# A change to a kernel

A Trainium2 kernel in Tile. Each change is traced through the code before it is run; then its result is given, and at the end why.

## The inputs

From the reference program:

~~~python
kernel_name = 'mk_seq_postln_d1_jaxref_r8_93a8d7'
~~~

The reference program's inputs, by name, type and shape:

~~~text
L0_attn_hidden_states: float32 [2, 512, 512]
L0_attn_Wq: float32 [512, 4096]
L0_attn_bq: float32 [4096]
L0_attn_Wk: float32 [512, 1024]
L0_attn_bk: float32 [1024]
L0_attn_Wv: float32 [512, 1024]
L0_attn_bv: float32 [1024]
L0_attn_Wo: float32 [4096, 512]
L0_attn_bo: float32 [512]
L0_ffn_W_base: float32 [512, 512]
L0_ffn_b_base: float32 [512]
L0_ffn_lora_A: float32 [16, 8, 512]
L0_ffn_lora_B: float32 [16, 512, 8]
L0_ffn_router_W: float32 [16, 512]
L0_ffn_router_b: float32 [16]
L0_ffn_domain_prior: float32 [16]
L0_ffn_active: int32 [4]
~~~

## The kernel

This version passes the check below. Lines that stand in the diff are not repeated here, as marked.

~~~python
from contextlib import ExitStack
import concourse.bass as bass
import concourse.tile as tile
from concourse import mybir
from concourse.bass import ds, ts
from concourse.masks import make_identity
from concourse._compat import with_exitstack
F32 = mybir.dt.float32
I32 = mybir.dt.int32
AF = mybir.ActivationFunctionType
ALU = mybir.AluOpType
AX = mybir.AxisListType
P = 128
H = 32
G = 8
R = H // G
D = 128
HALF = D // 2
THETA = 10000.0
MASKED = -3.0e38
LN_EPS = 1e-5
PRIOR_EPS = 1e-12
SCALING = 2.0
@with_exitstack
def postln_layer_kernel(
    ctx: ExitStack,
    tc: tile.TileContext,
    x: bass.AP,
    Wq: bass.AP,
    bq: bass.AP,
    Wk: bass.AP,
    bk: bass.AP,
    Wv: bass.AP,
    bv: bass.AP,
    Wo: bass.AP,
    bo: bass.AP,
    W_base: bass.AP,
    b_base: bass.AP,
    lora_A: bass.AP,
    lora_B: bass.AP,
    router_W: bass.AP,
    router_b: bass.AP,
    domain_prior: bass.AP,
    active: bass.AP,
    rope: bass.AP,
    out: bass.AP,
):
    nc = tc.nc
    B, S, HID = x.shape
    NT = B * S // P
    TPB = S // P
    KC = HID // P
    E_TOT, RK, _ = lora_A.shape
    O = W_base.shape[0]
    OC = O // P
    EA = active.shape[0]
    EAR = EA * RK
    NU = G * B
    BJ = O // P
    BLK = 32
    QB = P // BLK
    UNIT = S // BLK
    VG = 2
    VN = VG * D
    SCALE = 1.0 / float(D) ** 0.5
    xf = x.flatten_outer_dims()
    outf = out.flatten_outer_dims()
    const = ctx.enter_context(tc.tile_pool(name="const", bufs=1))
    wow = ctx.enter_context(tc.tile_pool(name="wow", bufs=2))
    work = ctx.enter_context(tc.tile_pool(name="work", bufs=2))
    small = ctx.enter_context(tc.tile_pool(name="small", bufs=8))
# ... lines 72 to 84 stand in the diff
    ident = const.tile([P, P], F32, name="ident")
    maskw = const.tile([P, S], F32, name="maskw")
    eps_sb = const.tile([P, 1], F32, name="eps_sb")
    zt = [const.tile([P, QB, TPB - 1 + par, QB, BLK], F32, name=f"zt_{par}") for par in range(2)]
    proj_stack = ExitStack()
    proj = proj_stack.enter_context(tc.tile_pool(name="proj", bufs=1))
    wts = proj_stack.enter_context(tc.tile_pool(name="wts", bufs=2))
    xT = proj.tile([P, KC, B * S], F32, name="xT")
    xs = proj.tile([P, B, 4, KC // 2, S // 2], F32, name="xs")
    setup_stack = ExitStack()
    setup = setup_stack.enter_context(tc.tile_pool(name="setup", bufs=1))
    wqk = {}
    wos = {}
    wvs = {}
    def load_k(g):
# ... lines 100 to 121 stand in the diff
    make_identity(nc, ident)
    nc.gpsimd.memset(maskw, 0.0)
    tri = setup.tile([P, QB, BLK], F32, name="tri")
    nc.gpsimd.memset(tri, 0.0)
    nc.gpsimd.affine_select(
        out=tri, in_=tri, pattern=[[-BLK, QB], [-1, BLK]], compare_op=ALU.is_ge,
        fill=MASKED, base=0, channel_multiplier=1,
    )
    for r in range(QB):
        nc.gpsimd.tensor_copy(maskw[ts(r, BLK), S - BLK :], tri[ts(r, BLK), r, :])
    nc.gpsimd.memset(eps_sb, LN_EPS)
    for z in zt:
        nc.gpsimd.memset(z, 0.0)
    bqk = setup.tile([H + G, D], F32, name="bqk")
    nc.scalar.dma_start(out=bqk[:H, :], in_=bq.rearrange("(h d) -> h d", d=D))
    nc.scalar.dma_start(out=bqk[H:, :], in_=bk.rearrange("(h d) -> h d", d=D))
# ... lines 138 to 154 stand in the diff
    act_p = setup.tile([P, EA], I32, name="act_p")
    act2 = active.rearrange("(a o) -> a o", o=1)
    nc.gpsimd.dma_start(out=act_e, in_=act2)
    for a in range(EA):
        nc.gpsimd.dma_start(out=act_er[ts(a, RK), :], in_=active[a : a + 1].partition_broadcast(RK))
    nc.gpsimd.dma_start(out=act_p, in_=active.partition_broadcast(P))
    lane = setup.tile([P, 1], I32, name="lane")
    nc.gpsimd.iota(lane, pattern=[[0, 1]], base=0, channel_multiplier=1)
    a_act = setup.tile([EAR, HID], F32, name="a_act")
    r_act = setup.tile([EA, HID], F32, name="r_act")
    rb_act = setup.tile([EA, 1], F32, name="rb_act")
    pr_act = setup.tile([EA, 1], F32, name="pr_act")
    b_act = setup.tile([P, EA, BJ * RK], F32, name="b_act")
    def gather_experts():
        def non_negative(idx, n, m, name):
            lift = setup.tile([n, m], I32, name=f"lift_{name}")
            nc.vector.tensor_scalar(lift, idx, 0.0, float(E_TOT), ALU.is_lt, ALU.mult)
            full = setup.tile([n, m], I32, name=f"full_{name}")
            nc.vector.tensor_tensor(full, idx, lift, ALU.add)
            return full
        full_e = non_negative(act_e, EA, 1, "e")
        full_er = non_negative(act_er, EAR, 1, "er")
        full_p = non_negative(act_p, P, EA, "p")
        rank = setup.tile([EAR, 1], I32, name="rank")
        nc.vector.tensor_single_scalar(rank, lane[:EAR, :], RK - 1, op=ALU.bitwise_and)
        idx_a = setup.tile([EAR, 1], I32, name="idx_a")
        row_a = setup.tile([EAR, 1], I32, name="row_a")
        nc.vector.tensor_scalar(row_a, full_er, float(RK), None, ALU.mult)
        nc.vector.tensor_tensor(idx_a, row_a, rank, ALU.add)
        row_b = setup.tile([P, EA], I32, name="row_b")
        nc.vector.tensor_scalar(row_b, full_p, float(P), None, ALU.mult)
        idx_b = setup.tile([P, EA], I32, name="idx_b")
        nc.vector.tensor_tensor(idx_b, row_b, lane.to_broadcast([P, EA]), ALU.add)
        def gather(dst, src, idx):
            nc.gpsimd.indirect_dma_start(
                out=dst, out_offset=None, in_=src,
                in_offset=bass.IndirectOffsetOnAxis(ap=idx, axis=0),
            )
        gather(a_act, lora_A.rearrange("e r n -> (e r) n"), idx_a)
        gather(r_act, router_W, full_e)
        gather(rb_act, router_b.rearrange("(e o) -> e o", o=1), full_e)
        gather(pr_act, domain_prior.rearrange("(e o) -> e o", o=1), full_e)
        for a in range(EA):
            gather(b_act[:, a, :], lora_B.rearrange("e (p j) r -> (e p) (j r)", j=BJ), idx_b[:, a : a + 1])
    def transpose_token_tile(dst, src, pool, tag, copy):
        tp = pool.tile([P, KC, P], F32, tag=tag, name="tp")
        for c in range(KC):
            nc.tensor.transpose(tp[:, c, :], src[:, ts(c, P)], ident)
        copy(dst, tp)
# ... lines 204 to 221 stand in the diff
    pr = {}
    def prior_weights(step):
        if step == 0:
            pr_eps = setup.tile([EA, 1], F32, name="pr_eps")
            nc.vector.tensor_scalar(pr_eps, pr_act, PRIOR_EPS, None, ALU.add)
            pr["lp"] = setup.tile([EA, 1], F32, name="lp")
            nc.scalar.activation(pr["lp"], pr_eps, AF.Ln)
        elif step == 1:
            lpb = setup.tile([EA, 1], F32, name="lpb")
            nc.vector.tensor_tensor(lpb, pr["lp"], rb_act, ALU.add)
            ones = setup.tile([EA, P], F32, name="ones")
            nc.vector.memset(ones, 1.0)
# ... lines 234 to 240 stand in the diff
    qT = {}
    v_sb = {}
    ropes = {}
    psq = {}
    sc = {}
    nmax = {}
    ptile = {}
    rden = {}
    db = {}
    pT = {}
    psc = {}
    ctxT = {}
    pwo = {}
    def unit(u):
        return u // B, u % B
    parts = [(u, i) for u in range(NU) for i in ((2, 3, 0, 1) if u == NU - 1 else range(TPB))]
    def v_mm(gg, t, c, pool, tag):
# ... lines 258 to 267 stand in the diff
        nc.tensor.matmul(
            psq[key], lhsT=wt[:, c, cols], rhs=xT[:, c, ts(b, S)], start=(c == 0), stop=(c == KC - 1))
    def rope_step(key, bias_col, part, dst):
        q = psq[key]
# ... lines 272 to 278 stand in the diff
        elif part == 1:
            nc.vector.scalar_tensor_tensor(
                t2[lo, :], q[hi, :], b_ap[hi, :], rope_sb[hi, 1, :], ALU.add, ALU.mult)
        else:
            nc.vector.scalar_tensor_tensor(
                t2[hi, :], q[lo, :], b_ap[lo, :], rope_sb[lo, 1, :], ALU.add, ALU.mult)
            nc.gpsimd.tensor_tensor(
                dst, t1[:].rearrange("p (n s) -> p n s", s=BLK), t2[:].rearrange("p (n s) -> p n s", s=BLK), ALU.add)
    def k_mm(u, c):
        g, b = unit(u)
        proj_mm(("k", u), ps_k, "k", wqk["k", g], slice(0, D), b, c)
    def k_rope(u, part):
        if part == 0:
            kT[u] = work.tile([P, UNIT, BLK], F32, tag="kT", name=f"kT_{u}")
        rope_step(("k", u), H + unit(u)[0], part, kT[u])
    CH = KC // 2
    TH = S // 2
    ws = {}
    halves = {}
    def x_sums(b):
        bl = [[xT[:, CH * k : CH * (k + 1), b * S + a * TH : b * S + (a + 1) * TH] for a in range(2)] for k in range(2)]
        t1, t2, t3, t4 = (xs[:, b, k] for k in range(4))
        nc.vector.tensor_tensor(t1, bl[0][1], bl[0][0], ALU.subtract)
        nc.vector.tensor_tensor(t2, bl[1][1], t1, ALU.subtract)
# ... lines 303 to 316 stand in the diff
                ps, lhsT=wt[:, c, :], rhs=xt[:, c, :], start=start and c == 0, stop=c == CH - 1,
                skip_group_check=True)
    def q_products(u, k, step):
        g, b = unit(u)
# ... lines 321 to 342 stand in the diff
    def q_sum(u, k, step):
        key = u, k
# ... lines 345 to 351 stand in the diff
            nc.scalar.copy(psq["q", u, 2 * k + 1][:, :TH], z["qx"])
        else:
            nc.vector.tensor_tensor(psq["q", u, 2 * k][:, TH:], z["qy"], z["u2"], ALU.add)
    def q_rope(u, r, part):
        if r == 1 and part == 0:
            qT[u] = work.tile([P, UNIT, R, BLK], F32, tag="qT", name=f"qT_{u}")
        rope_step(("q", u, r), unit(u)[0] * R + r, part, qT[u][:, :, r, :])
    def width(s):
        p, n = divmod(s, QB)
        return p, n, (parts[p][1] * QB + n + 1) * BLK
    def score(s):
        p, n, w = width(s)
        u, i = parts[p]
        sc[s] = ps_sc.tile([P, S], F32, tag="sc", name="sc")
        nc.tensor.matmul(
            sc[s][:, :w], lhsT=qT[u][:, i * QB + n].rearrange("p r s -> p (r s)"),
            rhs=kT[u][:].rearrange("p n s -> p (n s)")[:, :w], start=True, stop=True)
    def masked_max(s):
        w = width(s)[2]
        nmax[s] = small.tile([P, 1], F32, tag="nmax", name="nmax")
        nc.vector.tensor_tensor_reduce(
            sc[s][:, :w], sc[s][:, :w], maskw[:, S - w :], -SCALE, -MASKED, ALU.add, ALU.min, nmax[s])
    def exponentials(s):
        w = width(s)[2]
        ptile[s] = work.tile([P, S], F32, tag="p", name=f"p_{s}", bufs=4)
        rden[s] = small.tile([P, 1], F32, tag="den", name="den")
        nc.scalar.activation(
            ptile[s][:, :w], sc[s][:, :w], AF.Exp, bias=nmax[s], scale=-1.0, accum_out=rden[s])
    def reciprocals(s):
        nc.vector.reciprocal(rden[s], rden[s])
    def normalise(s):
        w = width(s)[2]
        nc.scalar.activation(ptile[s][:, :w], ptile[s][:, :w], AF.Copy, scale=rden[s])
    def blocks_transposed(s):
        p, n, w = width(s)
        i = parts[p][1]
        z, last = zt[i % 2], TPB - 2 + i % 2
        if i:
            nc.vector.transpose(
                z[:, :, last - i : last, n, :].rearrange("p q j s -> p j q s"), ptile[s][:, : i * P])
        nc.vector.transpose(z[:, : n + 1, last, n, :], ptile[s][:, i * P : w])
    def blocks_out(p):
        i = parts[p][1]
        z, last = zt[i % 2], TPB - 2 + i % 2
        db[p] = dram.tile([QB, BLK, R, (i + 1) * P], F32, tag=f"db{i}", name=f"db_{p}")
        for r in range(R):
            nc.sync.dma_start(
                out=db[p][:, :, r, :].rearrange("q t x -> t q x"),
                in_=z[ts(r, BLK), :, last - i : last + 1].rearrange("t q j n s -> t q (j n s)"))
    def blocks_in(p):
        i = parts[p][1]
        pT[p] = work.tile([P, R, (TPB - 1 + i % 2) * P], F32, tag=f"pT{i % 2}", name=f"pT_{p}", bufs=1)
        nc.sync.dma_start(out=pT[p][:, :, : (i + 1) * P], in_=db[p][:].rearrange("q t r x -> (q t) r x"))
    def weigh(p, j):
        u, i = parts[p]
        g, b = unit(u)
        if j == 0:
            psc[p] = ps_ctx.tile([P, R, P], F32, tag="ctx", name="pc")
        nc.tensor.matmul(
# ... lines 411 to 424 stand in the diff
        nc.vector.tensor_tensor(x_sb[:, t, :], pwo[p], x_sb[:, t, :], ALU.add)
    class Norm:
        def __init__(self, pool, n, name):
            self.mv = pool.tile([P, n, 2], F32, name=f"mv_{name}")
            self.rstd = pool.tile([P, n], F32, name=f"rstd_{name}")
            self.pool = pool
        def stats(self, i, src):
            st = self.pool.tile([P, 6], F32, tag="st", name="st", bufs=2)
            nc.vector.bn_stats(st, src)
            nc.vector.bn_aggr(self.mv[:, i, :], st)
        def root(self, lo, hi):
            nc.scalar.activation(self.rstd[:, lo:hi], self.mv[:, lo:hi, 1], AF.Sqrt, bias=eps_sb)
            nc.vector.reciprocal(self.rstd[:, lo:hi], self.rstd[:, lo:hi])
        def apply(self, i, src):
            nc.vector.tensor_scalar(
                src, src, self.mv[:, i, 0:1], self.rstd[:, i : i + 1], ALU.subtract, ALU.mult)
    class Ffn:
        def __init__(self, name, tiles, pool):
            self.name, self.pool, self.n = name, pool, len(tiles)
            self.where = tiles
            self.tiles = [x_sb[:, t, :] for t in tiles]
            self.norm1 = Norm(pool, self.n, f"a{name}")
            self.norm2 = Norm(pool, self.n, f"f{name}")
            self.xT, self.py, self.y = {}, {}, {}
        def own(self, shape, name):
            return self.pool.tile(shape, F32, name=f"{name}_{self.name}")
        def centre(self, i):
            self.norm1.apply(i, self.tiles[i])
        def transpose(self, i, pool, tag):
            self.xT[i] = self.pool.tile([P, KC, P], F32, tag=f"x1T{self.where[i] % TPB}", name=f"x1T_{self.where[i]}")
            transpose_token_tile(self.xT[i], self.tiles[i], pool, tag, nc.scalar.copy)
        def route(self, i):
            if i == 0:
                self.zl = ps_k.tile([P, self.n, EAR + EA], F32, tag="k", name="zl")
            for c in range(KC):
                nc.tensor.matmul(
                    self.zl[:, i, :], lhsT=self.xT[i][:, c, :], rhs=arT[:, c, :],
                    start=(c == 0), stop=(c == KC - 1))
        def logits(self):
            n = self.n
            self.lg = self.own([P, n, EA], "lg")
            lp_all = lp_bc.unsqueeze(1).to_broadcast([P, n, EA])
            nc.vector.tensor_tensor(self.lg, self.zl[:, :, EAR:], lp_all, ALU.add)
            nmx = self.own([P, n], "nmx")
            nc.vector.tensor_reduce(nmx, self.lg, AX.X, ALU.max, negate=True)
            nc.vector.tensor_tensor(
                self.lg, self.lg, nmx.unsqueeze(2).to_broadcast([P, n, EA]), ALU.add)
        def alphas(self):
            n = self.n
            al = self.own([P, n, EA], "al")
            nc.scalar.activation(al, self.lg, AF.Exp)
            sm = self.own([P, n], "sm")
            nc.vector.tensor_reduce(sm, al, AX.X, ALU.add)
            nc.vector.reciprocal(sm, sm)
            nc.vector.tensor_scalar(sm, sm, SCALING, None, ALU.mult)
            nc.vector.tensor_tensor(al, al, sm.unsqueeze(2).to_broadcast([P, n, EA]), ALU.mult)
            self.zs = self.own([P, n, EA, RK], "zs")
            for i in range(n):
                nc.vector.tensor_tensor(
                    self.zs[:, i],
                    self.zl[:, i, :EAR].rearrange("p (a r) -> p a r", r=RK),
                    al[:, i, :].unsqueeze(2).to_broadcast([P, EA, RK]),
                    ALU.mult,
                )
        def low_rank(self):
            self.zT = self.own([EAR + 1, self.n, P], "zT")
            nc.gpsimd.memset(self.zT[EAR:, :, :], 1.0)
            tz = ps_k.tile([EAR, self.n, P], F32, tag="k", name="tz")
            for i in range(self.n):
                nc.tensor.transpose(tz[:, i, :], self.zs[:, i].rearrange("p a r -> p (a r)"), ident)
            nc.vector.tensor_copy(self.zT[:EAR], tz)
        def base(self, i, c, pool, tag):
            if c == 0:
                self.py[i] = pool.tile([P, O], F32, tag=tag, name="py")
            nc.tensor.matmul(
                self.py[i], lhsT=self.xT[i][:, c, :], rhs=wbT[:, c, :], start=(c == 0), stop=False)
        def finish(self, i):
            nc.tensor.matmul(self.py[i], lhsT=self.zT[:, i, :], rhs=bmT, start=False, stop=True)
            t = self.where[i]
            self.y[i] = self.pool.tile([P, O], F32, tag=f"y{t % TPB}", name=f"y_{t}")
            nc.vector.tensor_tensor(self.y[i], self.py[i], self.tiles[i], ALU.add)
            self.norm2.stats(i, self.y[i])
        def store(self, i):
            self.norm2.apply(i, self.y[i])
            nc.sync.dma_start(out=outf[ts(self.where[i], P), :], in_=self.y[i])
    NP = len(parts)
# ... lines 511 to 562 stand in the diff
        gv, tv = divmod(2 * (uk - 3) + (l >= 11), NT)
        gv += 1
        new_v = 0 < gv < G // VG and l in (7, 8, 11, 12) and (gv > 1 or tv >= 3)
# ... lines 566 to 581 stand in the diff
            masked_max(T - 1)
            exponentials(T - 1)
        if 0 <= T - 2 < T_END:
            reciprocals(T - 2)
        if 0 <= T - 4 < T_END:
            blocks_transposed(T - 4)
            if (T - 4) % QB == QB - 1:
                blocks_out((T - 4) // QB)
        if T % QB == 1 and 0 <= T // QB - 2 < NP:
# ... lines 591 to 623 stand in the diff
    setup_stack.close()
    T_PROJ = T_END - 19
    for T in range(T_SETUP, T_PROJ):
        slot(T)
    proj_stack.close()
    ffn_pool = ctx.enter_context(tc.tile_pool(name="ffn", bufs=1))
    wb_sb = ffn_pool.tile([P, OC, HID], F32, name="wb_sb")
    nc.sync.dma_start(out=wb_sb, in_=W_base.rearrange("(c p) n -> p c n", p=P))
    wbT = ffn_pool.tile([P, KC, O], F32, name="wbT")
    order = [i for u, i in parts if u == NU - 1]
    f0 = Ffn("0", list(range(TPB)), ffn_pool)
    fa = Ffn("1a", [TPB + i for i in order[:2]], ffn_pool)
    fb = Ffn("1b", [TPB + i for i in order[2:]], ffn_pool)
    E = T_END
# ... lines 638 to 667 stand in the diff
    for k in range(2):
        fb.centre(k)
    for k in range(2):
        for c in range(KC):
            fa.base(k, c, ps_sc, "sc")
    f0.norm2.root(0, TPB)
# ... lines 674 to 680 stand in the diff
    fb.logits()
    fb.alphas()
    fb.base(0, 0, ps_q, "qx")
    for k in range(2):
        fa.finish(k)
    for c in range(1, KC):
        fb.base(0, c, ps_q, "qx")
    fa.norm2.root(0, 2)
    for k in range(2):
        fa.store(k)
    fb.low_rank()
    fb.base(1, 0, ps_q, "qy")
    fb.finish(0)
    for c in range(1, KC):
        fb.base(1, c, ps_q, "qy")
    fb.norm2.root(0, 1)
    fb.store(0)
    fb.finish(1)
    fb.norm2.root(1, 2)
    fb.store(1)
_INS = [
    'L0_attn_hidden_states', 'L0_attn_Wq', 'L0_attn_bq', 'L0_attn_Wk', 'L0_attn_bk', 'L0_attn_Wv',
    'L0_attn_bv', 'L0_attn_Wo', 'L0_attn_bo', 'L0_ffn_W_base', 'L0_ffn_b_base', 'L0_ffn_lora_A',
    'L0_ffn_lora_B', 'L0_ffn_router_W', 'L0_ffn_router_b', 'L0_ffn_domain_prior', 'L0_ffn_active',
]
_OUTS = [((2, 512, 512), 'float32')]
def _rope_tables(S):
    import numpy as np
    half = np.arange(HALF, dtype=np.float32) / np.float32(HALF)
    inv_freq = np.float32(1.0) / np.float32(THETA) ** half
    ang = (np.arange(S, dtype=np.float32)[None, :] * inv_freq[:, None]).astype(np.float32)
    cos = np.cos(ang.astype(np.float64))
    sin = np.sin(ang.astype(np.float64))
    c = np.concatenate([cos, cos])
    s = np.concatenate([sin, -sin])
    q = 1.0 / np.sqrt(D)
    return np.ascontiguousarray(np.stack([c * q, s * q, c, s], axis=1).astype(np.float32))
def kernel(**inputs):
    import numpy as _np
    import concourse.bacc as _bacc
    import concourse.tile as _tile
    from concourse import mybir as _mybir
    from concourse.bass_utils import run_bass_kernel_spmd as _run
    nc = _bacc.Bacc("TRN2", target_bir_lowering=False, num_devices=1)
    arrays, args = {}, []
    given = [(name, _np.ascontiguousarray(inputs[name])) for name in _INS]
    given.append(("rope_tables", _rope_tables(_OUTS[0][0][1])))
    for name, a in given:
        arrays[f"in_{name}_dram"] = a
        args.append(nc.dram_tensor(f"in_{name}_dram", a.shape, _mybir.dt.from_np(a.dtype), kind="ExternalInput").ap())
    for i, (shape, dtype) in enumerate(_OUTS):
        dt = _mybir.dt.from_np(_np.dtype(dtype))
        args.append(nc.dram_tensor(f"out_{i}_dram", shape, dt, kind="ExternalOutput").ap())
    with _tile.TileContext(nc) as tc:
        postln_layer_kernel(tc, *args)
    r = _run(nc, [arrays], core_ids=[0])
    got = tuple(r.results[0][f"out_{i}_dram"] for i in range(len(_OUTS)))
    return got[0]
~~~

## The check

Each version is built for the chip and then run in the instruction-level simulator with its race detector on. The run must end, and the outputs must be finite and agree with the reference within bounds. A version can fail by a data race, a semaphore race, a deadlock, NaN or inf, wrong values, a read of memory that it has not written, or a refusal by the build. The simulator fills memory that was never written with NaN and refuses most reads of bytes that still belong to an earlier tile. Tile gives a tile its slot at its first write; tiles of one tag take their slots in the order in which the code first writes them, while other ready work may be reordered; a deadlock over slots is found when the kernel is built. The race detector takes semaphore waits and drains, with what follows from them, as order. Queue order serves between TensorE's matmuls and transposes, except in the row-tile case below; on another engine it does not order a compute instruction's write after an earlier compute instruction's read, whatever the distance. It also counts as data races, when nothing orders them, two engines on one PSUM bank and 32-partition quadrant, reads included; two matmuls from different row tiles of one tiling mode into one bank and quadrant; and two Pool instructions in which different Q7 cores both read or both write the same 16 partitions, the cores being counted from each operand's start partition. A wait on an engine's compute instruction covers its earlier compute instructions. Most reads of SBUF or PSUM bytes last written under another tensor's name are refused, padding included.

## Change 1, to the kernel above

~~~diff
--- before.py
+++ after.py
@@ -72,13 +72,12 @@
     ps_q = ctx.enter_context(tc.tile_pool(name="ps_q", bufs=1, space=bass.MemoryType.PSUM))
     ps_k = ctx.enter_context(tc.tile_pool(name="ps_k", bufs=1, space=bass.MemoryType.PSUM))
     ps_sc = ctx.enter_context(tc.tile_pool(name="ps_sc", bufs=2, space=bass.MemoryType.PSUM))
-    ps_ctx = ctx.enter_context(tc.tile_pool(name="ps_ctx", bufs=2, space=bass.MemoryType.PSUM))
+    ps_ctx = ctx.enter_context(tc.tile_pool(name="ps_ctx", bufs=1, space=bass.MemoryType.PSUM))
     ps_wo = ctx.enter_context(tc.tile_pool(name="ps_wo", bufs=1, space=bass.MemoryType.PSUM))
     dram = ctx.enter_context(tc.tile_pool(name="dram", bufs=2, space=bass.MemoryType.DRAM))
     x_sb = const.tile([P, NT, HID], F32, name="x_sb")
     rope_sb = const.tile([P, 2, S], F32, name="rope_sb")
     bqkT = const.tile([P, H + G], F32, name="bqkT")
-    bv_bc = const.tile([P, G * D], F32, name="bv_bc")
     arT = const.tile([P, KC, EAR + EA], F32, name="arT")
     bmT = const.tile([EAR + 1, O], F32, name="bmT")
     lp_bc = const.tile([P, EA], F32, name="lp_bc")
@@ -100,22 +99,21 @@
         wk_g = wts.tile([P, KC, D], F32, tag="wk_g", name=f"wk_{g}")
         nc.sync.dma_start(out=wk_g, in_=Wk[:, ts(g, D)].rearrange("(c p) n -> p c n", p=P))
         wqk["k", g] = wk_g
-    def load_q(g, pieces=1):
-        wq_g = wts.tile([P, KC, R * D], F32, tag="wq_g", name=f"wq_{g}")
-        n = R * D // pieces
-        for k in range(pieces):
-            nc.sync.dma_start(
-                out=wq_g[:, :, ts(k, n)],
-                in_=Wq[:, g * R * D + k * n : g * R * D + (k + 1) * n].rearrange("(c p) n -> p c n", p=P))
-        wqk["q", g] = wq_g
-    def load_wo(g):
-        wo_g = wow.tile([P, R, HID], F32, tag="wo_g", name=f"wo_{g}")
+    def load_q(g, k):
+        wq_g = wts.tile([P, KC, 2 * D], F32, tag="wq_g", name=f"wq_{g}_{k}", bufs=3)
+        lo = (g * R + 2 * k) * D
+        nc.sync.dma_start(out=wq_g, in_=Wq[:, lo : lo + 2 * D].rearrange("(c p) n -> p c n", p=P))
+        wqk["q", g, k] = wq_g
+    def load_wo(g, key=None):
+        wo_g = wow.tile([P, R, HID], F32, tag="wo_g", name=f"wo_{key or g}")
         nc.sync.dma_start(out=wo_g, in_=Wo[ts(g, R * D), :].rearrange("(r p) n -> p r n", p=P))
-        wos[g] = wo_g
+        wos[key or g] = wo_g
     def load_wv(gg):
         wv_g = wts.tile([P, KC, VN], F32, tag="wv_g", name=f"wv_{gg}", bufs=1)
         nc.sync.dma_start(out=wv_g, in_=Wv[:, ts(gg, VN)].rearrange("(c p) n -> p c n", p=P))
-        wvs[gg] = wv_g
+        bv_g = wts.tile([P, VN], F32, tag="bv_g", name=f"bv_{gg}")
+        nc.sync.dma_start(out=bv_g, in_=bv[ts(gg, VN)].partition_broadcast(P))
+        wvs[gg] = wv_g, bv_g
     def load_x(t, n):
         nc.sync.dma_start(
             out=x_sb[:, t : t + n, :], in_=xf[t * P : (t + n) * P, :].rearrange("(t p) n -> p t n", p=P))
@@ -138,17 +136,17 @@
     for t in range(TPB):
         load_x(t, 1)
     load_k(0)
-    load_q(0, 2)
+    load_q(0, 0)
+    load_q(0, 1)
     load_wv(0)
     nc.sync.dma_start(out=rope_sb, in_=rope[:, 2:4, :])
     load_x(TPB, 2)
     load_x(TPB + 2, 2)
-    nc.sync.dma_start(out=bv_bc, in_=bv.partition_broadcast(P))
     bo_bc = setup.tile([P, HID], F32, name="bo_bc")
     nc.sync.dma_start(out=bo_bc, in_=bo.partition_broadcast(P))
     nc.sync.dma_start(out=bmT[EAR : EAR + 1, :], in_=b_base.rearrange("(a n) -> a n", a=1))
     load_wo(0)
-    load_q(1)
+    load_q(1, 0)
     load_k(1)
     act_e = setup.tile([EA, 1], I32, name="act_e")
     act_er = setup.tile([EAR, 1], I32, name="act_er")
@@ -204,18 +202,18 @@
     b_jar = setup.tile([P, BJ, EA, RK], F32, name="b_jar")
     def lora_weights(step):
         if step == 0:
-            ta = ps_wo.tile([P, KC, EAR], F32, tag="wo", name="ta")
+            ta = ps_wo.tile([P, KC, EAR], F32, tag="wx", name="ta")
             for c in range(KC):
                 nc.tensor.transpose(ta[:, c, :], a_act[:, ts(c, P)], ident[:EAR, :EAR])
             nc.vector.tensor_copy(arT[:, :, :EAR], ta)
             nc.vector.tensor_copy(b_jar, b_act.rearrange("p a (j r) -> p j a r", r=RK))
         elif step == 1:
-            tr = ps_wo.tile([P, KC, EA], F32, tag="wo", name="tr")
+            tr = ps_wo.tile([P, KC, EA], F32, tag="wx", name="tr")
             for c in range(KC):
                 nc.tensor.transpose(tr[:, c, :], r_act[:, ts(c, P)], ident[:EA, :EA])
             nc.vector.tensor_copy(arT[:, :, EAR:], tr)
         else:
-            tbm = ps_wo.tile([EAR, BJ, P], F32, tag="wo", name="tbm")
+            tbm = ps_wo.tile([EAR, BJ, P], F32, tag="wx", name="tbm")
             for j in range(BJ):
                 nc.tensor.transpose(tbm[:, j, :], b_jar[:, j, :, :].rearrange("p a r -> p (a r)"), ident)
             nc.vector.tensor_copy(bmT[:EAR, :].rearrange("k (p j) -> k j p", j=BJ), tbm)
@@ -234,7 +232,7 @@
             pr["rep"] = setup.tile([EA, P], F32, name="lp_rep")
             nc.vector.tensor_scalar(pr["rep"], ones, lpb, None, ALU.mult)
         else:
-            pl = ps_wo.tile([P, EA], F32, tag="wo", name="pl")
+            pl = ps_wo.tile([P, EA], F32, tag="wx", name="pl")
             nc.tensor.matmul(pl, lhsT=pr["rep"], rhs=ident[:EA, :EA], start=True, stop=True)
             nc.vector.tensor_copy(lp_bc, pl)
     kT = {}
@@ -258,10 +256,10 @@
         if c == 0:
             psq["v", gg, t] = pool.tile([P, VN], F32, tag=tag, name="pv")
         nc.tensor.matmul(
-            psq["v", gg, t], lhsT=xT[:, c, ts(t, P)], rhs=wvs[gg][:, c, :], start=(c == 0), stop=(c == KC - 1))
+            psq["v", gg, t], lhsT=xT[:, c, ts(t, P)], rhs=wvs[gg][0][:, c, :], start=(c == 0), stop=(c == KC - 1))
     def v_out(gg, t):
         v_sb[gg, t] = work.tile([P, VN], F32, tag="v", name=f"v_{gg}_{t}", bufs=11)
-        nc.vector.tensor_tensor(v_sb[gg, t], psq["v", gg, t], bv_bc[:, ts(gg, VN)], ALU.add)
+        nc.vector.tensor_tensor(v_sb[gg, t], psq["v", gg, t], wvs[gg][1], ALU.add)
     def proj_mm(key, pool, tag, wt, cols, b, c):
         if c == 0:
             psq[key] = pool.tile([P, S], F32, tag=tag, name="pp")
@@ -272,7 +270,7 @@
         lo, hi = slice(0, HALF), slice(HALF, P)
         b_ap = bqkT[:, bias_col : bias_col + 1]
         if part == 0:
-            ropes[key] = wts.tile([P, S], F32, tag="t1", name="t1"), wts.tile([P, S], F32, tag="t2", name="t2")
+            ropes[key] = proj.tile([P, S], F32, tag="t1", name="t1"), proj.tile([P, S], F32, tag="t2", name="t2")
         t1, t2 = ropes[key]
         if part == 0:
             nc.vector.scalar_tensor_tensor(t1, q, b_ap, rope_sb[:, 0, :], ALU.add, ALU.mult)
@@ -303,14 +301,16 @@
         nc.vector.tensor_tensor(t3, bl[1][1], bl[0][1], ALU.subtract)
         nc.vector.tensor_tensor(t4, bl[1][0], t2, ALU.subtract)
     def w_block(g, k, head, c_half):
-        return wqk["q", g][:, CH * c_half : CH * (c_half + 1), ts(2 * k + head, D)]
+        return wqk["q", g, k][:, CH * c_half : CH * (c_half + 1), ts(head, D)]
+    def strassen_sums(engine, a11, a12, a21, a22, s1, s2, s4):
+        engine.tensor_tensor(s1, a21, a22, ALU.add)
+        engine.tensor_tensor(s2, s1, a11, ALU.subtract)
+        engine.tensor_tensor(s4, a12, s2, ALU.subtract)
+        engine.tensor_tensor(a21, a11, a21, ALU.subtract)
     def w_sums(g, k):
-        w = ws[g, k] = proj.tile([P, 4, CH, D], F32, tag=f"ws{k}", name=f"ws_{g}_{k}")
-        a11, a12, a21, a22 = (w_block(g, k, h, c) for h in range(2) for c in range(2))
-        nc.gpsimd.tensor_tensor(w[:, 0], a21, a22, ALU.add)
-        nc.gpsimd.tensor_tensor(w[:, 1], w[:, 0], a11, ALU.subtract)
-        nc.gpsimd.tensor_tensor(w[:, 2], a11, a21, ALU.subtract)
-        nc.gpsimd.tensor_tensor(w[:, 3], a12, w[:, 1], ALU.subtract)
+        w = ws[g, k] = proj.tile([P, 3, CH, D], F32, tag=f"ws{k}", name=f"ws_{g}_{k}")
+        strassen_sums(
+            nc.gpsimd, *(w_block(g, k, h, c) for h in range(2) for c in range(2)), *(w[:, n] for n in range(3)))
     def product(ps, wt, xt, start):
         for c in range(CH):
             nc.tensor.matmul(
@@ -321,22 +321,22 @@
         key = u, k
         w = ws[g, k]
         x1, x2 = (xT[:, CH * c : CH * (c + 1), ts(b, S)] for c in range(2))
-        if step == 0:
-            halves[key] = {n: ps_q.tile([P, TH], F32, tag=n, name=n) for n in ("qx", "qy")}
+        if step == 1:
+            halves[key] = {"qx": ps_q.tile([P, TH], F32, tag="qx", name="qx")}
             product(halves[key]["qx"], w_block(g, k, 0, 0), x1[:, :, :TH], True)
+        elif step == 2:
+            halves[key]["qy"] = ps_q.tile([P, TH], F32, tag="qy", name="qy")
+            product(halves[key]["qy"], w_block(g, k, 0, 1), x2[:, :, :TH], True)
         elif step == 6:
-            halves[key]["qz"] = ps_wo.tile([P, TH], F32, tag="wo", name="qz")
-            product(halves[key]["qz"], w_block(g, k, 0, 1), x2[:, :, :TH], True)
-        elif step == 1:
+            product(halves[key]["qx"], w[:, 1], xs[:, b, 1], False)
+        elif step == 5:
             product(halves[key]["qy"], w[:, 0], xs[:, b, 0], True)
-        elif step == 2:
-            product(halves[key]["qx"], w[:, 1], xs[:, b, 1], False)
-        elif step == 3:
-            product(halves[key]["qx"], w[:, 2], xs[:, b, 2], False)
+        elif step == 7:
+            product(halves[key]["qx"], w_block(g, k, 1, 0), xs[:, b, 2], False)
         elif step == 4:
             product(halves[key]["qx"], w_block(g, k, 1, 1), xs[:, b, 3], False)
         else:
-            product(halves[key]["qy"], w[:, 3], x2[:, :, TH:], False)
+            product(halves[key]["qy"], w[:, 2], x2[:, :, TH:], False)
     def q_copy(u, k, name):
         part = halves[u, k][name] = proj.tile([P, TH], F32, tag=name, name=name)
         nc.scalar.copy(part, halves[u, k]["qx"])
@@ -345,7 +345,7 @@
         z = halves[key]
         if step == 0:
             psq["q", u, 2 * k] = proj.tile([P, S], F32, tag="raw0", name="q0", bufs=2)
-            nc.vector.tensor_tensor(psq["q", u, 2 * k][:, :TH], z["qz"], z["p1"], ALU.add)
+            nc.vector.tensor_tensor(psq["q", u, 2 * k][:, :TH], z["qy"], z["p1"], ALU.add)
         elif step == 2:
             psq["q", u, 2 * k + 1] = proj.tile([P, S], F32, tag="raw1", name="q1")
             nc.vector.tensor_tensor(psq["q", u, 2 * k + 1][:, TH:], z["qy"], z["u3"], ALU.add)
@@ -411,14 +411,62 @@
             psc[p], lhsT=v_sb[g // VG, b * TPB + j][:, ts(g % VG, D)], rhs=pT[p][:, :, ts(j, P)],
             start=(j == 0), stop=(j == i))
     def context_out(p):
-        ctxT[p] = work.tile([P, R, P], F32, tag="ctxT", name=f"ctxT_{p}")
+        ctxT[p] = work.tile([P, R, P], F32, tag="ctxT", name=f"ctxT_{p}", bufs=3)
         nc.scalar.copy(ctxT[p], psc[p])
+    NHALF = HID // 2
+    wt = {}
+    cs = {}
+    pw = {}
+    def wo_block(g, c_half, n_half):
+        return wos[g][:, CH * c_half : CH * (c_half + 1), ts(n_half, NHALF)]
+    def wo_sums(g, step):
+        if step == 0:
+            wt[g] = wow.tile([P, 3, CH, NHALF], F32, tag="wt", name=f"wt_{g}", bufs=1)
+            nc.vector.tensor_tensor(wt[g][:, 0], wo_block(g, 0, 1), wo_block(g, 0, 0), ALU.subtract)
+            nc.vector.tensor_tensor(wt[g][:, 1], wo_block(g, 1, 1), wt[g][:, 0], ALU.subtract)
+        else:
+            nc.vector.tensor_tensor(wo_block(g, 0, 1), wo_block(g, 1, 1), wo_block(g, 0, 1), ALU.subtract)
+            nc.vector.tensor_tensor(wt[g][:, 2], wo_block(g, 1, 0), wt[g][:, 1], ALU.subtract)
+    def ctx_block(k, head, c_half):
+        return ctxT[2 * k + head][:, CH * c_half : CH * (c_half + 1), :]
+    def ctx_sums(k):
+        c = cs[k] = work.tile([P, 3, CH, P], F32, tag="cs", name=f"cs_{k}", bufs=1)
+        strassen_sums(
+            nc.gpsimd, *(ctx_block(k, h, c_half) for h in range(2) for c_half in range(2)), *(c[:, n] for n in range(3)))
+    def wo_products(k, step):
+        g = unit(parts[2 * k][0])[0]
+        if step == 0:
+            pw[k, "x"] = ps_wo.tile([P, NHALF], F32, tag="wx", name="wx")
+            product(pw[k, "x"], ctx_block(k, 0, 0), wo_block(g, 0, 0), True)
+        elif step == 1:
+            pw[k, "y"] = ps_wo.tile([P, NHALF], F32, tag="wy", name="wy")
+            product(pw[k, "y"], ctx_block(k, 0, 1), wo_block(g, 1, 0), True)
+        elif step == 2:
+            product(pw[k, "x"], cs[k][:, 1], wt[g][:, 1], False)
+        elif step == 3:
+            product(pw[k, "y"], cs[k][:, 0], wt[g][:, 0], True)
+        elif step == 4:
+            product(pw[k, "x"], ctx_block(k, 1, 0), wo_block(g, 0, 1), False)
+        elif step == 6:
+            product(pw[k, "x"], ctx_block(k, 1, 1), wt[g][:, 2], False)
+        elif step == 7:
+            product(pw[k, "y"], cs[k][:, 2], wo_block(g, 1, 1), False)
+    def wo_add(k, bank, head, n_half):
+        u, i = parts[2 * k + head]
+        into = x_sb[:, unit(u)[1] * TPB + i, ts(n_half, NHALF)]
+        nc.vector.tensor_tensor(into, pw[k, bank], into, ALU.add)
+    def wo_adds(k, step):
+        for bank, head, n_half in {
+            1: (("x", 0, 0),), 2: (("y", 0, 0),), 3: (("x", 0, 1),), 5: (("x", 1, 1), ("y", 1, 1)),
+            7: (("x", 1, 0),), 8: (("y", 0, 1),),
+        }.get(step, ()):
+            wo_add(k, bank, head, n_half)
     def wo_mm(p, r):
         u, i = parts[p]
         if r == 0:
-            pwo[p] = ps_wo.tile([P, HID], F32, tag="wo", name="po")
+            pwo[p] = ps_wo.tile([P, HID], F32, tag=("wx", "wy")[p % 2], name="po")
         nc.tensor.matmul(
-            pwo[p], lhsT=ctxT[p][:, r, :], rhs=wos[unit(u)[0]][:, r, :], start=(r == 0), stop=(r == R - 1))
+            pwo[p], lhsT=ctxT[p][:, r, :], rhs=wos["last"][:, r, :], start=(r == 0), stop=(r == R - 1))
     def wo_out(p):
         u, i = parts[p]
         t = unit(u)[1] * TPB + i
@@ -511,52 +559,54 @@
     T_END = QB * NP
     T_BEGIN = -24
     LAG_CTX = 12
-    LAG_WO = 16
+    LAG_WO = 20
+    LAST = QB * (NP - TPB)
     extra = {}
     def put(slot, f):
         extra.setdefault(slot, []).append(f)
     copies = (nc.vector.tensor_copy, nc.scalar.copy)
+    spare = ((ps_wo, "wx"), (ps_wo, "wy"), (ps_ctx, "ctx"), (ps_sc, "sc"))
     for t in range(TPB, NT):
         put(T_BEGIN + 3 + t, lambda t=t: transpose_token_tile(
-            xT[:, :, ts(t, P)], x_sb[:, t, :], ps_ctx, "ctx", nc.scalar.copy))
+            xT[:, :, ts(t, P)], x_sb[:, t, :], *spare[t % 4], nc.scalar.copy))
     put(T_BEGIN + 11, lambda: x_sums(1))
     def v_tile(gg, t, pool, tag):
         for c in range(KC):
             v_mm(gg, t, c, pool, tag)
         v_out(gg, t)
-    for t in range(TPB):
-        put(T_BEGIN + 1 + 2 * t, lambda t=t: v_tile(0, t, ps_wo, "wo"))
-        put(T_BEGIN + 11 + 2 * t, lambda t=t: v_tile(0, TPB + t, ps_wo, "wo"))
-        if t < 3:
-            put(1 + 4 * t, lambda t=t: v_tile(1, t, ps_wo, "wo"))
-    put(-5, lambda: load_wv(1))
-    put(-4, gather_experts)
+    put(T_BEGIN + 4, gather_experts)
+    for n, (gg, t) in enumerate([(0, t) for t in range(NT)] + [(1, t) for t in range(3)]):
+        put(2 * n - 3, lambda n=n, gg=gg, t=t: v_tile(gg, t, *spare[n % 2]))
     for k in range(3):
-        put(5 + 2 * k, lambda k=k: prior_weights(k))
-        put(11 + 2 * k, lambda k=k: lora_weights(k))
+        put(-9 + 2 * k, lambda k=k: prior_weights(k))
+        put(12 + 2 * k, lambda k=k: lora_weights(k))
+    put(-7, lambda: load_q(1, 1))
+    put(12, lambda: load_wv(1))
+    put(9, lambda: load_wo(1))
     for t in range(NT):
         put(2 + t, lambda t=t: nc.gpsimd.tensor_tensor(x_sb[:, t, :], x_sb[:, t, :], bo_bc, ALU.add))
     for g in range(1, G):
         for k in range(R // 2):
             put(2 * UNIT * (g - 1) + 8 * k, lambda g=g, k=k: w_sums(g, k))
     for g in range(2, G):
-        put(2 * UNIT * (g - 2) + 7, lambda g=g: (load_q(g), load_k(g)))
-    put(6, lambda: load_wo(1))
-    for g in range(2, G):
-        put(2 * UNIT * (g - 2) + 49, lambda g=g: load_wo(g))
+        put(2 * UNIT * (g - 1) - 24, lambda g=g: (load_q(g, 0), load_k(g)))
+        put(2 * UNIT * (g - 1) - 1, lambda g=g: load_q(g, 1))
+        put(2 * UNIT * (g - 2) + 53, lambda g=g: load_wo(g))
+    put(2 * UNIT * (G - 2) + 53, lambda: load_wo(G - 1, "last"))
     for gg in range(2, G // VG):
         put(4 * UNIT * (gg - 1) + 30, lambda gg=gg: load_wv(gg))
+    for g in range(G):
+        for k in range(2):
+            put(2 * UNIT * g + LAG_WO - 1 + k, lambda g=g, k=k: wo_sums(g, k))
     def slot(T):
-        pc, j = divmod(T - LAG_CTX, QB)
-        if not 0 <= pc < NP or j > parts[pc][1]:
-            pc = None
-        if pc is not None:
-            weigh(pc, j)
         uq, step = divmod(T + 24, UNIT)
         kq, step = divmod(step, 8)
         now = 0 <= uq < NU
         if now and step in (0, 1, 2, 4, 5, 6):
-            q_products(uq, kq, (0, 1, 2, None, 3, 4, 5)[step])
+            q_products(uq, kq, {0: 2, 1: 6, 2: 5, 4: 7, 5: 4, 6: 3}[step])
+        un, kn = (uq, 1) if kq == 0 else (uq + 1, 0)
+        if 0 <= un < NU and step == 7:
+            q_products(un, kn, 1)
         uk, l = divmod(T + UNIT, UNIT)
         if 0 < uk < NU and l < KC:
             k_mm(uk, l)
@@ -566,16 +616,22 @@
         if new_v:
             for c in range(2):
                 v_mm(gv, tv, 2 * (l in (8, 12)) + c, ps_k, "k")
-        pw, r = divmod(T - LAG_WO, QB)
-        if not 0 <= pw < NP or r < 2:
-            pw = None
-        if pw is not None:
-            wo_mm(pw, 2 * (r - 2))
-            wo_mm(pw, 2 * (r - 2) + 1)
+        kw, sw = divmod(T - LAG_WO, 8)
+        products = 0 <= kw < LAST // 8
+        if products:
+            wo_products(kw, sw)
+        pl, r = divmod(T - 18, QB)
+        plain = NP - TPB <= pl < NP and r >= 2
+        if plain:
+            wo_mm(pl, 2 * (r - 2))
+            wo_mm(pl, 2 * (r - 2) + 1)
         if 0 <= T < T_END:
             score(T)
-        if now and step == 0:
-            q_products(uq, kq, 6)
+        pc, j = divmod(T - LAG_CTX, QB)
+        if not 0 <= pc < NP or j > parts[pc][1]:
+            pc = None
+        if pc is not None:
+            weigh(pc, j)
         if 0 <= T - 3 < T_END:
             normalise(T - 3)
         if 0 <= T - 1 < T_END:
@@ -591,33 +647,44 @@
             blocks_in(T // QB - 2)
         if pc is not None and j == parts[pc][1]:
             context_out(pc)
-        if now and step in (0, 2, 4):
-            q_copy(uq, kq, ("p1", "u2", "u3")[step // 2])
+        if 0 <= (T - LAG_WO + 1) // 8 < LAST // 8 and (T - LAG_WO + 1) % 8 == 0:
+            ctx_sums((T - LAG_WO + 1) // 8)
+        if 0 <= un < NU and step == 7:
+            q_copy(un, kn, "p1")
+        if now and step in (2, 4):
+            q_copy(uq, kq, ("u2", "u3")[step // 2 - 1])
         if now and step in (1, 5, 7):
             q_sum(uq, kq, step // 2)
         ur, sr = divmod(T + 24 - 6, UNIT)
         kr, sr = divmod(sr, 8)
         if 0 <= ur < NU and sr < 6:
             q_rope(ur, 2 * kr + (sr < 3), sr % 3)
-        if 0 <= uk < NU and KC <= l < KC + 3:
-            k_rope(uk, l - KC)
+        if 0 <= uk < NU and l in (KC, KC + 1):
+            for c in ((0,), (1, 2))[l - KC]:
+                k_rope(uk, c)
         if new_v and l in (8, 12):
             v_out(gv, tv)
-        if pw is not None and r == QB - 1:
-            wo_out(pw)
+        if products:
+            wo_adds(kw, sw)
+        if sw == 0 and 0 < kw <= LAST // 8:
+            wo_adds(kw - 1, 8)
+        if plain and r == QB - 1:
+            wo_out(pl)
         for f in extra.pop(T, ()):
             f()
     ctx.enter_context(tc.manual_schedule())
     for t in range(TPB):
-        transpose_token_tile(xT[:, :, ts(t, P)], x_sb[:, t, :], ps_ctx, "ctx", copies[t % 2])
+        transpose_token_tile(xT[:, :, ts(t, P)], x_sb[:, t, :], *spare[t], copies[t % 2])
     x_sums(0)
-    tb = ps_wo.tile([P, H + G], F32, tag="wo", name="tb")
+    tb = ps_wo.tile([P, H + G], F32, tag="wx", name="tb")
     nc.tensor.transpose(tb, bqk, ident[: H + G, : H + G])
     nc.vector.tensor_copy(bqkT, tb)
     for k in range(R // 2):
         w_sums(0, k)
     for c in range(KC):
         k_mm(0, c)
+    q_products(0, 0, 1)
+    q_copy(0, 0, "p1")
     T_SETUP = 20
     for T in range(T_BEGIN, T_SETUP):
         slot(T)
@@ -638,30 +705,30 @@
     for c in range(OC):
         put(T_PROJ + 2 + c, lambda c=c: transpose_token_tile(wbT[:, :, ts(c, P)], wb_sb[:, c, :], ps_k, "k", nc.scalar.copy))
     for k in range(TPB):
-        put(E - 13 + QB * k, lambda k=k: f0.norm1.stats(k, f0.tiles[k]))
-    put(E + 1, lambda: f0.norm1.root(0, TPB))
+        put(E + (-3, -2, 4, 4)[k], lambda k=k: f0.norm1.stats(k, f0.tiles[k]))
+    put(E + 5, lambda: f0.norm1.root(0, TPB))
     for k in range(TPB):
-        put(E + 1 + k // 2, lambda k=k: f0.centre(k))
-        put(E + 3 + k // 2, lambda k=k: f0.transpose(k, ps_q, ("qx", "qy")[k % 2]))
-        put(E + 5, lambda k=k: f0.route(k))
-    put(E + 5, f0.logits)
-    put(E + 6, f0.alphas)
+        put(E + 5 + k // 2, lambda k=k: f0.centre(k))
+        put(E + 7 + k // 2, lambda k=k: f0.transpose(k, ps_q, ("qx", "qy")[k % 2]))
+        put(E + 9, lambda k=k: f0.route(k))
+    put(E + 9, f0.logits)
+    put(E + 10, f0.alphas)
     banks = ((ps_sc, "sc"), (ps_sc, "sc"), (ps_q, "qx"), (ps_q, "qy"))
-    for k in range(TPB):
+    for n, k in enumerate(order):
         for c in range(KC):
-            put(E + 6 + 2 * k + c // 2, lambda k=k, c=c: f0.base(k, c, *banks[k]))
-    put(E + 9, f0.low_rank)
-    for k in range(TPB):
-        put(E + 10 + k // 2 + 2 * (k == TPB - 1), lambda k=k: f0.finish(k))
+            put(E + 10 + 2 * n + c // 2, lambda n=n, k=k, c=c: f0.base(k, c, *banks[n]))
+    put(E + 13, f0.low_rank)
+    for n, k in enumerate(order):
+        put(E + (14, 14, 16, 17)[n], lambda k=k: f0.finish(k))
     for k in range(2):
-        put(E + 3 + QB * k, lambda k=k: fa.norm1.stats(k, fa.tiles[k]))
-        put(E + 11 + QB * k, lambda k=k: fb.norm1.stats(k, fb.tiles[k]))
-        put(E + 10, lambda k=k: fa.centre(k))
-        put(E + 12, lambda k=k: fa.transpose(k, ps_ctx, "ctx"))
-        put(E + 13, lambda k=k: fa.route(k))
-    put(E + 9, lambda: fa.norm1.root(0, 2))
-    put(E + 14, fa.logits)
-    for T in range(T_PROJ, E + QB + LAG_WO - 4):
+        put(E + 5 + QB * k, lambda k=k: fa.norm1.stats(k, fa.tiles[k]))
+        put(E + 13 + QB * k, lambda k=k: fb.norm1.stats(k, fb.tiles[k]))
+        put(E + 11, lambda k=k: fa.centre(k))
+        put(E + 14, lambda k=k: fa.transpose(k, ps_ctx, "ctx"))
+        put(E + 15, lambda k=k: fa.route(k))
+    put(E + 10, lambda: fa.norm1.root(0, 2))
+    put(E + 15, fa.logits)
+    for T in range(T_PROJ, E + 18):
         slot(T)
     fb.norm1.root(0, 2)
     fa.alphas()
@@ -674,7 +741,7 @@
     for k in range(TPB):
         f0.store(k)
     for k in range(2):
-        fb.transpose(k, ps_ctx, "ctx")
+        fb.transpose(k, ps_wo, ("wx", "wy")[k])
     fa.low_rank()
     for k in range(2):
         fb.route(k)
~~~

### Trace

1. The hunks in order.
- `ps_ctx` goes from 2 banks to 1; `bv_bc` goes.
- Wq is loaded in halves (tag `wq_g`, bufs=3); `load_wo` takes a key; `load_wv` also loads `bv_g`.
- The preamble loads follow suit; lora and prior tiles move to tag `wx`.
- v reads `wvs[gg][0]` and `[1]`; `t1`/`t2` move to `proj` (bufs=1).
- `strassen_sums` overwrites a21; `ws` holds 3 blocks.
- `q_products` is renumbered; `qz` becomes `qy`.
- `ctxT` gets bufs=3; Wo becomes a seven-product scheme with `wt`, `cs`, banks `wx`/`wy`; the last four parts stay plain.
- The slot table, `slot`, the prologue and the FFN tail are retimed.

2. Sizes. With S=512: UNIT=16, QB=TPB=KC=R=4, NU=16, NP=64, T_END=256, LAST=240. PSUM: qx, qy, k, sc×2, ctx, wx, wy make 8 banks of 8. SBUF per partition: bv_bc −4, wq −4, ws −2, t1/t2 −4, bv_g +2, ctxT +2, wt +6, cs +3 KiB, a net fall of 1. After `proj` closes, the rest is 7 KiB larger, but `proj` and `wts` free well over the roughly 36 KiB of large FFN tiles.

3. Does the q algebra hold with a21 overwritten? s1=a21+a22, s2=s1−a11, s4=a12−s2, then a21=a11−a21. Steps 0,1,2,4,5,6 run products 2,6,5,7,4,3; product 1 runs at step 7 before. Step 1: `qy`+`p1` = P2+P1. Step 2 copies U2 from qx, as product 5 restarts qy. Step 4 copies U3. Step 5: qy+u3 = P5+U3, and qx with P4 is copied. Step 7: qy(P5+P3)+u2. All four blocks are right. Original a21 is never multiplied after the sums.

4. Does bufs=1 on qx/qy collide with the early product? New qx is written at step 7; the old one was last read at step 5. New qy starts at step 0 after the step 7 read. `halves[key]` is created by product 1, which the prologue issues for (0,0). `ws[g,0]` is needed at T=32g−25 and made at 32g−32; `ws[g,1]` at 32g−17 against 32g−24. Old readers end at 32g−34 and 32g−26. Closed.

5. Single `t1`/`t2`: can a k rope open inside a q rope? q parts sit at (T+18)%8 = 0..5. k parts sit at (T+16)%16 = 4,5, which are (T+18)%16 = 6,7. They never interleave.

6. `wq_g` slots. Tiles are written (0,0),(0,1),(1,0),(1,1),… For g≥2, (g,0) at 32g−56 follows the last read of (g−2,1) at 32g−59; (g,1) at 32g−33 follows (g−1,0) at 32g−35. But `put(-7, lambda: load_q(1, 1))` needs (0,0), which unit 1 still reads at T=−3 (product 4). Is this a deadlock? The DMA waits on the sync queue alone. Later sync work starts with `blocks_out` at T=7; TensorE work through T=−3 depends on loads issued earlier. No cycle exists if other queues proceed past it, as the slot rule allows other ready work. The printed lines do not show how the manual schedule treats a queued wait, so a small doubt stays.

7. v. Tiles n=0..10 run at T=−3..17, alternating `wx` and `wy`. `load_wv(1)` at 12 comes after wv_0's last read at 11; (1,0) runs at 13. Batch 0's v is complete before the first `weigh` at 12, and the eleven buffers hold exactly 8+3. Lora at 12,14,16 and prior at −5 finish with `wx` before products begin at 20.

8. Wo algebra. `wo_sums`: wt0=b12−b11, wt1=b22−wt0, b12←b22−b12, wt2=b21−wt1. Step 0 x=P1, step 1 y=P2, step 2 x=U2, step 3 y=P5, step 4 x=U3, step 6 x+=P4, step 7 y+=P3. Adds: 1 and 2 give c11, 3 gives U2 to c12, 5 gives U3 and P5 to c22, 7 gives c21, 8 gives P5+P3 to c12. Each add is coded before the next write of its bank; `wo_adds(kw - 1, 8)` comes at sw=0, before y restarts at step 1. Each restart sets `start`, and x and y are separate banks, so neither clears the other's bits, by the Trainium skill's PSUM page.

9. Lifetimes. `ctx_sums(k)` at 19+8k follows `context_out(2k+1)`, at latest 19+8k and earlier in the slot. ctxT[2k+3] is written at 24+8k+i, after ctxT[2k]'s last read at 21+8k. `cs[k+1]` at 27+8k is coded after step 7's read in that slot. `wt[g]` at 32g+19 follows the read at 32g+18. The in-place b12 at 32g+20 precedes step 4 at 32g+24.

10. Wo loads. `load_wo(g)` at 53+32(g−2) follows the final read at 51+32(g−2). "last" at 245 follows wo_6's end at 243 and keeps an unmodified copy for parts 60–63. `key or g` gives 0 for the first load, so `wos[0]` exists.

11. Pool operands: ctxT, cs, wq and ws are all SBUF, starting at partition 0, so the cores keep to their own partitions. DVE adds take one PSUM input each. No operand rule is broken.

12. Tail. k=29 ends with adds 8 at 260. Plain parts run at 260–261, 264–265, 268–269, 272–273, inside `range(T_PROJ, E + 18)`. Their contexts come out at 254, 259, 260, 265. f0 stats for tiles 0,1 run at 253,254 (adds finish at 252); tiles 2,3 at 260 after that slot's adds. fa stats at 261 and 265, fb at 269 and 273, match each `wo_out`.

13. FFN tags. fa uses x1T2/x1T3, written at E+14; `order` makes f0's bases of 2 and 3 finish by E+13. fb uses x1T0/x1T1 after the loop, after E+17. zl, tz, zl follow one another in `ps_k` at E+9, E+13, E+15. fb's transposes use wx/wy after part 63's `wo_out`. `finish` at 14,14,16,17 follows each last base and `low_rank` at E+13.

14. Weighing. The one oddity is the early `load_q(1, 1)`; its wait ends at a TensorE read that needs nothing behind it. The riskiest new access is the in-place overwrite of `ctxT`, closed by Tile's dependencies and the rewritten products that want a11−a21 there. The forecast is a pass, with a residual chance of a build-time slot deadlock.

Verdict before the run: it passes the check (chance of passing: 77 in 100).

### Result

The version passed the check. It also gave the right result on a Trainium2 chip.

## Why change 1 passed

A near version deadlocked:

~~~text
DeadlockException: Deadlock detected!
Tile tp_6788 (needed by I-6789, InstMatmult from kernel.py::200) is waiting for a slot of tag 'ctx' of pool 'ps_ctx' (bufs=1); all of that tag's slots are held by tp_6781.
Tile x1T_6_6780 (needed by I-6786, InstTensorCopy from kernel.py::201) is waiting for a slot of tag 'x1T2' of pool 'ffn' (bufs=1); all of that tag's slots are held by x1T_2_6692.
If the tiles on a line above must be live at the same time, raise bufs= for their tag or give some of them another tag.
  line 801, in kernel: with _tile.TileContext(nc) as tc:
~~~

From that version to this one:

~~~diff
--- before.py
+++ after.py
@@ -715,16 +715,16 @@
     put(E + 10, f0.alphas)
     banks = ((ps_sc, "sc"), (ps_sc, "sc"), (ps_q, "qx"), (ps_q, "qy"))
-    for k in range(TPB):
+    for n, k in enumerate(order):
         for c in range(KC):
-            put(E + 10 + 2 * k + c // 2, lambda k=k, c=c: f0.base(k, c, *banks[k]))
+            put(E + 10 + 2 * n + c // 2, lambda n=n, k=k, c=c: f0.base(k, c, *banks[n]))
     put(E + 13, f0.low_rank)
-    for k in range(TPB):
-        put(E + 14 + k // 2 + 2 * (k == TPB - 1), lambda k=k: f0.finish(k))
+    for n, k in enumerate(order):
+        put(E + (14, 14, 16, 17)[n], lambda k=k: f0.finish(k))
     for k in range(2):
         put(E + 5 + QB * k, lambda k=k: fa.norm1.stats(k, fa.tiles[k]))
         put(E + 13 + QB * k, lambda k=k: fb.norm1.stats(k, fb.tiles[k]))
         put(E + 11, lambda k=k: fa.centre(k))
-        put(E + 13, lambda k=k: fa.transpose(k, ps_ctx, "ctx"))
-        put(E + 14, lambda k=k: fa.route(k))
+        put(E + 14, lambda k=k: fa.transpose(k, ps_ctx, "ctx"))
+        put(E + 15, lambda k=k: fa.route(k))
     put(E + 10, lambda: fa.norm1.root(0, 2))
     put(E + 15, fa.logits)
~~~

The easiest place to break is the FFN tail, where second-batch tiles reuse `tag=f"x1T{self.where[i] % TPB}"`. `fa` holds tiles 6 and 7, so it takes the bufs=1 slots x1T2 and x1T3 from f0's tiles 2 and 3.

Here `for n, k in enumerate(order):` with `order` = 2, 3, 0, 1 issues f0's bases for tile 2 at E+10 and E+11, and for tile 3 at E+12 and E+13. `put(E + 14, lambda k=k: fa.transpose(k, ps_ctx, "ctx"))` then comes after every reader of both slots.

In the near version tile 2's bases stood at E+14 and E+15, tile 3's at E+16 and E+17, yet `fa.transpose` ran at E+13. The message shows the copy I-6786 waiting for x1T2, held by x1T_2_6692. That copy frees tp_6781, the only `ctx` bank, for which tp_6788 waits at I-6789. The bases that would release x1T_2 are coded behind I-6789 on TensorE; they are the likely closing link, since the message does not name them.

The rule comes from the check's text and the message: a tile gets its slot at first write, and under a manual schedule, with a bufs=1 tag, the holder's remaining readers must not stand in an engine's queue behind the waiter or behind an instruction that waits on it.

The trace in hindsight. Step 13 decided it: "`order` makes f0's bases of 2 and 3 finish by E+13", against a transpose at E+14. Recounted, the bases of tiles 2 and 3 run at E+10 to E+13, those of tiles 0 and 1 at E+14 to E+17, and the four finishes at E+14, 14, 16 and 17. Step 14 ranked the in-place `ctxT` overwrite above this place, although the slot order is what the near version broke.

Step 6's doubt about `load_q(1, 1)` rested on the unprinted behaviour of the manual schedule. (0,0) is last read at T=−3, and the build's success settles that the wait resolves. The pass and the chip run also bear out the product order of steps 3 and 8.

To carry over. When tail work is retimed under a manual schedule and a later tile reuses a bufs=1 tag, check that every reader of the earlier tile is coded before the new tile's first write and before any TensorE instruction that waits on that write.
